# A change to a kernel

A Trainium2 kernel in raw Bass. Each change is traced through the code before it is run; then its result is given, and at the end why.

## The inputs

From the reference program:

~~~python
kernel_name = 'mk_metaformer_d1_conv_nchw768_r4_ed4381'
~~~

The reference program's inputs, by name, type and shape:

~~~text
x: float32 [8, 192, 16, 16]
L0_conv_Wq: float32 [192, 192]
L0_conv_Wk: float32 [192, 192]
L0_conv_Wv: float32 [192, 192]
L0_conv_Wo_w: float32 [192, 192]
L0_conv_Wo_b: float32 [192]
L0_conv_rel_pos_bias: float32 [12, 225]
L0_conv_rel_coords: int32 [64, 64]
L0_ffn_gate_w: float32 [192, 6]
L0_ffn_gate_b: float32 [6]
L0_ffn_w1: float32 [6, 192, 768]
L0_ffn_b1: float32 [6, 768]
L0_ffn_w2: float32 [6, 768, 192]
L0_ffn_b2: float32 [6, 192]
~~~

## The kernel

This version passes the check below. Parts that the changes do not touch are left out, as marked.

~~~python
import concourse.bass as bass
from concourse import mybir
from contextlib import ExitStack
import numpy as np
B, C, IMG = 8, 192, 16
WIN = 8
L = WIN * WIN
NH, HD = 12, 16
P = 128
N = B * IMG * IMG
NT = N // P
CH = C // 2
PAIRS = CH // (2 * HD)
E, F = 6, 768
FT = F // P
NREL = (2 * WIN - 1) ** 2
CAP = N + P
PADROW = E * CAP
NBLK = (2 * N + E * (P - 1)) // P
ROW = C + 2
SKIP = 1 << 20
EP = 8
PART = 3
PLACE = (0, 2, 1)
REST = C - P
NCH = 2 * E
EARLY = [("rest", 0), ("down", 0), ("rest", 1), ("down", 1), ("rest", 2), ("down", 2), ("rest", 3), ("down", 3),
# ... lines 28 to 30 left out
NPART = 2 * E + NCH
HW_F = F // 2
APART = (3, 5, 7, 9, 11, 13)
RC = 512
NSTEP = L * L // RC
MS = RC // L
GM = 14
NGRP = -(-L // GM)
# ... lines 39 to 45 stand in the diff
                  ("relrow", 2)):
    _at[_name] = (_n, _n + _w)
    _n += _w
NCONST = _n
def constants():
# ... lines 51 to 55 left out
    put("ident", np.eye(P))
    put("before", p[:, None] < p[None, :])
    put("parity", (p[:, None] // HD) % 2 == np.arange(2)[None, :])
# ... lines 59 to 127 stand in the diff
        gw_m = [xg[:, 0, CH:CG], xg[:, 1, 0:EP]]
        wo_c = [[pT[0:CH, 2 * n + k, 0:CH + k] for k in range(2)] for n in range(2)]
        crdi = qT[0:L, 0, 0:L].bitcast(i32)
        crdf = qT[0:L, 0, L:2 * L]
        crdc = qT[0:L, 1, 0:L // 2].bitcast(bf16)
# ... lines 133 to 136 left out
        padrow = row[1][1]
        rowin = [row[n][0] for n in range(2)]
# ... lines 139 to 143 left out
        seen = sb("seen", [P, E], bf16)
        slot_p = sb("slot_p", [P, 2, E])
# ... lines 146 to 169 stand in the diff
            a, b = (up_ps[:, 0, :], up_ps[:, 1, :]) if t.last() else (bank7, bank[3])
            return a[:, 0:3 * P], b[:, 0:3 * P]
        def gathered(m):
            g = m // GM
            at = up_ps[:, g, :] if g < 4 else bank[2][:, :]
# ... lines 175 to 177 left out
        def bank_y(par):
            return bank[1 + 2 * par]
# ... lines 180 to 185 left out
        ident = cst[:, slice(*_at["ident"])]
        before = cst[:, slice(*_at["before"])]
# ... lines 188 to 192 left out
        s_crd, s_gwl, s_wol, s_ones, s_eye = (sem(n) for n in ("s_crd", "s_gwl", "s_wol", "s_ones", "s_eye"))
        p_mean, v_gwm, p_woc, v_woc, p_wom, v_wom = (sem(n) for n in ("p_mean", "v_gwm", "p_woc", "v_woc", "p_wom", "v_wom"))
        s_xin = [sem("s_xin0"), sem("s_xin1")]
        s_raw1 = [sem("s_raw10"), sem("s_raw11")]
        s_raw2 = [sem("s_raw20"), sem("s_raw21")]
        s_set, s_rel, s_apart = sem("s_set"), sem("s_rel"), sem("s_apart")
        s_parts, s_rows = sem("s_parts"), sem("s_rows")
        s_cast, p_crd, p_bc, s_hot, p_gat, s_bias = (sem(n) for n in ("s_cast", "p_crd", "p_bc", "s_hot", "p_gat", "s_bias"))
        s_hi, s_lo = sem("s_hi"), sem("s_lo")
# ... lines 202 to 211 left out
        s_scat = [sem("s_scat0"), sem("s_scat1")]
        p_tot, v_tab, v_gate, a_gate, s_pad = (sem(n) for n in ("p_tot", "v_tab", "v_gate", "a_gate", "s_pad"))
        s_rowin = [sem("s_rowin0"), sem("s_rowin1")]
        p_bx, p_up, p_hT, p_dn = (sem(n) for n in ("p_bx", "p_up", "p_hT", "p_dn"))
        a_hi, a_gelu, a_ylow = (sem(n) for n in ("a_hi", "a_gelu", "a_ylow"))
# ... lines 217 to 222 stand in the diff
        s_out = sem("s_out")
        FIRST, LAST = -2, NT + 2
# ... lines 225 to 233 left out
            def after(self, k):
                return not self.fixed or self.n >= k
# ... lines 236 to 246 stand in the diff
        block = ctx.enter_context(nc.Block())
        @block.sync
        def _(sp):
            def load_x(t):
                if not t.there():
                    return
                if t.after(2):
                    sp.wait_ge(p_x, t.n - 1)
# ... lines 255 to 264 stand in the diff
                kind, m = EARLY[n]
                if m >= 2:
                    sp.wait_ge(s_lo, EARLY.index((kind, m - 2)) + 1)
                if kind == "rest":
# ... lines 269 to 290 left out
                load_early(n)
            load_x(Tile(0, 3))
# ... lines 293 to 299 stand in the diff
                    if isinstance(i, int) and i == 0:
                        sp.wait_ge(s_lo, EARLY.index(("down", 2)) + 1)
                    else:
                        sp.wait_ge(s_lo, NEARLY + 2 * i - 1)
                    load_down(DOWN0 + i, 0)
                if r == 1 and (not isinstance(i, int) or i < E):
                    if isinstance(i, int) and i == 0:
                        sp.wait_ge(s_lo, EARLY.index(("rest", 4)) + 1)
                    else:
                        sp.wait_ge(s_lo, NEARLY + 2 * i)
                    load_first(i)
            for s in range(0, 3):
# ... lines 312 to 318 stand in the diff
            with sp.Fori(LOOP_A, E - 1) as i:
                slot_(i, 0)
# ... lines 321 to 326 left out
            def load_rows(b, par):
                if not isinstance(b, int) or b >= 2:
                    sp.wait_ge(v_ring, b - 1)
                at = sp.value_load(off_i[0:1, bass.ds(b, 1)], min_val=0, max_val=PADROW)
                if isinstance(b, int) and b == 0:
# ... lines 332 to 346 stand in the diff
                sp.dma_start(back[:, 2 * b:2 * b + 2, :], made_v[b]).then_inc(s_back[b], 16)
            for b in range(B):
                sp.wait_ge(a_z, b + 1)
                sp.dma_start(out_v[b], oc[b]).then_inc(s_out, 16)
            sp.wait_ge(s_out, 16 * B)
        @block.gpsimd
        def _(pool):
            def rstd_of(t, ready, mv_, veps_, rstd_, g_v, g_r, eps):
                if not t.there():
                    return
                wait_apart(pool, ready, t.n + 1)
                pool.tensor_scalar(veps_[:, :], mv_[:, 1:2], eps, None, ALU.add).then_inc(g_v, 1)
# ... lines 359 to 369 stand in the diff
                                   w2s[:, bass.ds(c * (FT // 2), FT // 2), 0:C].bitcast(f32), ALU.subtract).then_inc(s_lo, 1)
            def early_lo(n):
                pool.wait_ge(s_hi, n + 1)
                kind, m = EARLY[n]
                if kind == "rest":
# ... lines 375 to 417 left out
            for s in range(NT, LAST + 1):
                slot_(s // 2, s % 2)
# ... lines 420 to 440 stand in the diff
            for k, a in enumerate((0, NREL - P)):
                act.dma_start(relraw[:, k, :], relT[a:a + P, :]).then_inc(s_const, 16)
# ... lines 443 to 491 left out
            def slot_(i, r):
# ... lines 493 to 512 left out
                    second_row(old)
                if now.fixed and now.n == 0:
# ... lines 515 to 522 stand in the diff
            def down_hi(c, par):
                act.activation(w2s[:, bass.ds(c * (FT // 2), FT // 2), 0:C], raw2[par][:, :, :], ACT.Copy).then_inc(s_hi, 1)
            def early_hi(n):
# ... lines 526 to 532 stand in the diff
            for n in range(2):
# ... lines 534 to 549 left out
            def gelu(b):
# ... lines 551 to 582 stand in the diff
            act.wait_ge(v_gate, 3)
            second_apart(APART[0])
            for b in range(B):
                if b + 1 < len(APART):
# ... lines 587 to 591 left out
        def _(dve):
            dve.memset(ones_f, 1.0)
            dve.memset(gw[:, :, E:EP], 0.0).then_inc(s_ones, 1)
            dve.memset(ones[:, :], 1.0)
# ... lines 596 to 602 stand in the diff
                    dve.memset(row[n][k][:, C:ROW], 0.0)
            dve.memset(gb[:, E:EP], NEG).then_inc(s_set, 1)
# ... lines 605 to 619 left out
            def rel_part(k):
                of = relrest[k - 2] if k >= 2 else relraw
# ... lines 622 to 628 left out
            for k in range(2):
                ins = dve.scalar_tensor_tensor(out=gw_m[k], in0=up_ps[0:CH, 3, 0:EP], scalar=-1.0 / C, in1=gw[:, k, :],
# ... lines 631 to 639 left out
            def bias_of(g):
                a, b = g * GM, min(L, (g + 1) * GM)
                at = up_ps[:, g, :] if g < 4 else bank[2][:, :]
# ... lines 643 to 815 left out
            def then(ins):
                step[0] += 1
                ins.then_inc(v_tab, 1)
                dve.wait_ge(v_tab, step[0])
            dve.wait_ge(s_table, 16)
            dve.wait_ge(p_tot, 1)
            dve.tensor_tensor(upto_f[:, :], bank[0][0:1, 0:E], region[0:1, :], ALU.subtract)
# ... lines 823 to 845 stand in the diff
            dve.wait_ge(v_gate, 1)
            dve.reciprocal(gates[:, 0, :], gtmp[:, :]).then_inc(v_gate, 1)
            dve.wait_ge(v_gate, 2)
            dve.tensor_tensor(gates[:, 1, :], gates[:, 1, :], gates[:, 0, :], ALU.mult).then_inc(v_gate, 1)
            dve.memset(xe[REST:REST + 2, :].bitcast(f32), 1.0)
            def x_parts(b, par):
                dve.wait_ge(p_bx, b + 1)
# ... lines 853 to 870 stand in the diff
                    dve.wait_ge(s_made[par], 16 * turn)
# ... lines 872 to 894 stand in the diff
                        dve.wait_ge(s_back[t // 2], 16)
# ... lines 896 to 911 left out
        def _(pe):
            def mm(o, a, b_, start=True, stop=True):
                return pe.matmul(o, a, b_, start=start, stop=stop)
# ... lines 915 to 958 left out
            def exponentials(t):
# ... lines 960 to 970 left out
                for x_ in range(NH // 2):
                    o = banks_pT(t)[x_ // 3][:, (x_ % 3) * P:(x_ % 3 + 1) * P]
                    at = 4 * (x_ % PAIRS) + 2 * (x_ // PAIRS)
# ... lines 974 to 985 left out
            def project(t, pieces=range(4)):
# ... lines 987 to 990 left out
                for piece in pieces:
                    w_sb, half = (wq, wk)[piece // 2], piece % 2
# ... lines 993 to 1098 left out
            for m in range(2):
                for k in range(2):
                    at = (2 * m + k) * P
# ... lines 1102 to 1119 left out
            def expert(b):
                return pe.value_load(exp_i[0:1, bass.ds(b, 1)], min_val=0, max_val=E - 1)
            def rows_in(b, par, done):
                pe.wait_ge(s_rowin[par], done)
                if not isinstance(b, int) or b >= 1:
                    pe.wait_ge(v_bx, b)
# ... lines 1126 to 1141 stand in the diff
                    pe.wait_ge(v_lo, 2 * b)
                for f in range(FT):
                    ins = pe.transpose(up_ps[:, 2 + f // 3, (f % 3) * P:(f % 3 + 1) * P], hid[:, f * P:(f + 1) * P], ident)
                ins.then_inc(p_hT, 1)
            def down(b, par, e):
                if not isinstance(b, int) or b >= 2:
                    pe.wait_ge(v_yrow, b - 1)
                at2 = e * (FT * 2 * C)
                w2f = w2s[:, :, :].rearrange("p a c -> p (a c)")
# ... lines 1151 to 1158 stand in the diff
            pe.wait_ge(s_lo, NPART)
            pe.wait_ge(s_rows, 16 * 2)
            e_now = expert(0)
# ... lines 1162 to 1181 stand in the diff
                parts = [z[t % 4]]
                if t not in APART:
                    pe.wait_ge(v_z, t + 1 - sum(u < t for u in APART))
# ... lines 1185 to 1195 left out
def kernel(x, L0_conv_Wq, L0_conv_Wk, L0_conv_Wv, L0_conv_Wo_w, L0_conv_Wo_b, L0_conv_rel_pos_bias,
# ... lines 1197 to 1199 left out
    c, table, places = constants()
# ... lines 1201 to 1213 left out
~~~

## The check

Each version is built for the chip and then run in the instruction-level simulator with its race detector on. The run must end, and the outputs must be finite and agree with the reference within bounds. A version can fail by a data race, a semaphore race, a deadlock, NaN or inf, wrong values, a read of memory that it has not written, or a refusal by the build. The simulator fills memory that was never written with NaN and refuses most reads of bytes that still belong to an earlier tile.

## Change 1, to the kernel above

~~~diff
--- before.py
+++ after.py
@@ -39,7 +39,12 @@
 NLOAD = 6
 CG = C // 2 + EP
 CW = C + EP
-TABLE = 11
+TABLE = 18
+SING, PAIR = 7, 15
+NUNIT = SING + PAIR
+PIECE = 3
+PW = F // PIECE
+WIDE = 2 * P
 _at = {}
 _n = 0
 for _name, _w in (("ident", P), ("before", P), ("parity", 2), ("experts", 2 * E), ("region", E),
@@ -59,69 +64,84 @@
     put("experts", np.tile(np.arange(E), 2)[None, :])
     put("region", (np.arange(E) * CAP)[None, :])
     put("relrow", np.stack([p, np.where(p >= 2 * P - NREL, p + NREL - P, -1)], 1))
-    table = np.concatenate([np.repeat(np.arange(NBLK), E), (np.arange(E)[None, :] <= np.arange(E)[:, None]).reshape(-1),
-                            np.arange(NBLK) * P]).astype(np.float32)[None, :]
+    unit = np.concatenate([np.arange(SING), np.arange(PAIR)])
+    table = np.concatenate([np.repeat(unit, E), (np.arange(E)[None, :] <= np.arange(E)[:, None]).reshape(-1),
+                            unit * np.repeat([P, WIDE], [SING, PAIR])]).astype(np.float32)[None, :]
     place = 2 * (p[:, None, None] + P * np.arange(NT)[None, :, None]) + np.arange(2)[None, None, :]
     places = np.concatenate([place.reshape(P, 2 * NT), np.full((P, 1), SKIP)], 1).astype(np.int32)
     return c, table, places
-def program(nc, x, wqT, wkT, wvT, woT, wo_b, relT, coords, gate_w, gate_b, w1, b1, w2, b2,
+def program(nc, x, wqT, wkT, wvT, woT, wo_b, relT, coords, gate_w, gate_b, w1_in, b1, w2_in, b2,
             const_d, table_d, place_d, out):
     f32, f32r, i32, u32 = mybir.dt.float32, mybir.dt.float32r, mybir.dt.int32, mybir.dt.uint32
     bf16 = mybir.dt.bfloat16
     ALU, ACT, AX = mybir.AluOpType, mybir.ActivationFunctionType, mybir.AxisListType
     NEG = -3.0e38
-    routed = nc.dram_tensor("routed", [PADROW + P, ROW], f32, kind="Internal").ap()
+    routed = nc.dram_tensor("routed", [PADROW + WIDE, ROW], f32, kind="Internal").ap()
     made = nc.dram_tensor("made", [2 * N, C], f32, kind="Internal").ap()
     with ExitStack() as ctx:
-        def sb(name, shape, dt=f32):
-            return ctx.enter_context(nc.sbuf_tensor(name, shape, dt))
+        def sb(name, shape, dt=f32, stage=ctx):
+            return stage.enter_context(nc.sbuf_tensor(name, shape, dt))
         def sem(name):
             return ctx.enter_context(nc.semaphore(name))
         cst = sb("cst", [P, NCONST])
         places = sb("places", [P, 2 * NT + 1], i32)
-        wq, wk, wv = (sb(n, [CH, 2, C]) for n in ("wq", "wk", "wv"))
-        wo = sb("wo", [CH + 1, 2, 2 * CG])
-        gw = sb("gw", [CH, 2, EP])
-        xg = sb("xg", [CH, 2, CG])
         gb, lg = sb("gb", [P, EP]), sb("lg", [P, EP])
-        w1h, w1m, w1l = (sb(n, [P, E, F], f32r) for n in ("w1h", "w1m", "w1l"))
-        w1e = sb("w1e", [REST + 2, E, F], f32r)
+        w1 = sb("w1all", [P, E, PIECE, 4, PW], f32r)
+        w1h, w1l, w1m = (w1[:, :, :, n, :] for n in range(3))
+        w1e = w1[0:REST + 2, :, :, 3, :]
         w2s = sb("w2s", [P, E * FT, 2 * C], f32r)
         b2all = sb("b2all", [P, E * C])
-        raw1 = [sb(f"raw1_{n}", [P, F]) for n in range(2)]
-        raw2 = [sb(f"raw2_{n}", [P, FT // 2, C]) for n in range(2)]
-        bias = sb("bias", [P, 2, NH, L], bf16)
-        eye = sb("eye", [P, P], bf16)
         ones = sb("ones", [P, P], bf16)
-        earlier = sb("earlier", [P, P], bf16)
         arena = sb("arena", [P, 4 * RC])
-        c_block = arena[0:1, 3 * RC:3 * RC + NBLK * E].rearrange("p (a b) -> p a b", a=NBLK)
-        c_upto = arena[0:1, 3 * RC + NBLK * E:3 * RC + NBLK * E + E * E].rearrange("p (a b) -> p a b", a=E)
-        c_row = arena[0:1, 3 * RC + (NBLK + E) * E:3 * RC + (NBLK + E) * E + NBLK]
-        c_all = arena[0:1, 3 * RC:3 * RC + (NBLK + E) * E + NBLK]
-        split = sb("split", [P, 4 * RC], f32r)
-        hTh = split[:, 0:F].rearrange("p (f t) -> p f t", f=FT)
-        hTl = split[:, F:2 * F].rearrange("p (f t) -> p f t", f=FT)
+        c_block = arena[0:1, 3 * RC:3 * RC + NUNIT * E].rearrange("p (a b) -> p a b", a=NUNIT)
+        c_upto = arena[0:1, 3 * RC + NUNIT * E:3 * RC + NUNIT * E + E * E].rearrange("p (a b) -> p a b", a=E)
+        c_row = arena[0:1, 3 * RC + (NUNIT + E) * E:3 * RC + (NUNIT + E) * E + NUNIT]
+        c_all = arena[0:1, 3 * RC:3 * RC + (NUNIT + E) * E + NUNIT]
         ytok = sb("ytok", [P, NT, 2 * CG])
-        b1raw = b2all[0:E, 0:F]
-        b1parts = [w1l[0:E, E - 1 - k, :] for k in range(2)]
-        xin = [sb("xin", [CH, 2, P]), arena[0:CH, RC:RC + 2 * P].rearrange("p (k n) -> p k n", k=2)]
-        xpad = sb("xpad", [P, ROW])
+        with ExitStack() as attention:
+            def early(name, shape, dt=f32):
+                return sb(name, shape, dt, attention)
+            wq, wk, wv = (early(n, [CH, 2, C]) for n in ("wq", "wk", "wv"))
+            wo = early("wo", [CH + 1, 2, 2 * CG])
+            gw = early("gw", [CH, 2, EP])
+            xg = early("xg", [CH, 2, CG])
+            raw1 = [early(f"raw1_{n}", [P, F]) for n in range(2)]
+            raw2 = [early(f"raw2_{n}", [P, FT // 2, C]) for n in range(2)]
+            bias = early("bias", [P, 2, NH, L], bf16)
+            eye = early("eye", [P, P], bf16)
+            earlier = early("earlier", [P, P], bf16)
+            xin0 = early("xin", [CH, 2, P])
+            xpad = early("xpad", [P, ROW])
+            xnT = early("xnT", [CH, 2, P])
+            qT = early("qT", [CH, 2, P])
+            kbd = early("kbd", [CH, 2, 2, 2, L])
+            vbd = [early(f"vbd{n}", [P, 2, NH // 2, 2, HD + 1]) for n in range(2)]
+            soft = early("soft", [P, 3 * NH * L])
+            oT = early("oT", [CH + 1, 2, P])
+            osb = early("osb", [P, C])
+        with ExitStack() as experts_stage:
+            def late(name, shape, dt=f32):
+                return sb(name, shape, dt, experts_stage)
+            fix = late("fix", [P, PIECE, 4, PW], f32r)
+            xh, xl, xm, xe = (late(n, [P, WIDE], f32r) for n in ("xh", "xl", "xm", "xe"))
+            hTh, hTl = (late(n, [P, FT, WIDE], f32r) for n in ("hTh", "hTl"))
+            wide = late("wide", [P, FT, WIDE])
+            ylow = [late(f"ylow{n}", [P, C]) for n in range(2)]
+        with ExitStack() as end:
+            z = [sb(f"z{n}", [P, C], f32, end)[:, :] for n in range(4)]
+            apart = [sb(f"apart{n}", [P, C], f32, end)[:, :] for n in range(len(APART))]
+            oc_more = [sb(f"oc{n}", [CH, 2, 2 * P], f32, end) for n in range(4)]
+        hid = wide[:, 0:3, :].rearrange("p a b -> p (a b)")
+        b1raw = b2all[0:E, 0:F].rearrange("e (q c) -> e q c", q=PIECE)
+        b1parts = [w1l[0:E, E - 1 - k, :, :] for k in range(2)]
+        xin = [xin0, arena[0:CH, RC:RC + 2 * P].rearrange("p (k n) -> p k n", k=2)]
         xn = xpad[:, 0:C]
-        xnT = sb("xnT", [CH, 2, P])
-        qT = sb("qT", [CH, 2, P])
-        kbd = sb("kbd", [CH, 2, 2, 2, L])
-        vbd = [sb(f"vbd{n}", [P, 2, NH // 2, 2, HD + 1]) for n in range(2)]
-        soft = sb("soft", [P, 3 * NH * L])
         prob = [soft[:, n * NH * L:(n + 1) * NH * L].rearrange("p (h m) -> p h m", h=NH) for n in range(2)]
         pT = soft[:, 2 * NH * L:3 * NH * L].rearrange("p (a b) -> p a b", a=NH // 2)
         hot = [ytok[:, 4:NT, :].rearrange("p a c -> p (a c)").bitcast(bf16)[:, 0:L * L].rearrange("p (m l) -> p m l", m=L),
                soft[:, :].bitcast(bf16)[:, 0:L * L].rearrange("p (m l) -> p m l", m=L)]
-        hid = pT[:, :, :].rearrange("p a b -> p (a b)")
-        oT = sb("oT", [CH + 1, 2, P])
         rmax = sb("rmax", [P, NH])
         inv = sb("inv", [P, NH])
-        osb = sb("osb", [P, C])
         relraw, *relrest = (osb[:, n * 2 * NH:(n + 1) * 2 * NH].rearrange("p (k h) -> p k h", k=2) for n in range(3))
         rel3 = osb[:, 6 * NH:9 * NH].bitcast(bf16).rearrange("p (k h t) -> p k h t", k=2, t=3)
         ones_f = xnT[0:CH, 0, 0:CH]
@@ -146,24 +166,23 @@
         slot = [sb(f"slot{n}", [P, 2], i32) for n in range(2)]
         gates = sb("gates", [P, 2, NT])
         gtmp = sb("gtmp", [P, NT])
-        tot_i, nb_i = (sb(n, [1, E], i32) for n in ("tot_i", "nb_i"))
-        tot_f, nb_f, last_f, upto_f, hop = (sb(n, [1, E]) for n in ("tot_f", "nb_f", "last_f", "upto_f", "hop"))
-        lead = sb("lead", [1, E + 1])
-        tri = arena[0:1, 0:E * E].rearrange("p (a b) -> p a b", a=E)
-        past, past_n = (arena[0:1, n * RC:n * RC + NBLK * E].rearrange("p (a b) -> p a b", a=NBLK) for n in (1, 2))
-        exp_f, base_f, off_f = (sb(n, [1, NBLK]) for n in ("exp_f", "base_f", "off_f"))
-        exp_i, off_i = (sb(n, [1, NBLK], i32) for n in ("exp_i", "off_i"))
-        xh, xl, xm, xe = (split[:, 2 * F + n * P:2 * F + (n + 1) * P] for n in range(4))
-        ylow = [prob[n][:, 6:9, :].rearrange("p a b -> p (a b)") for n in range(2)]
+        tot_i, nb_i, two_i = (sb(n, [1, E], i32) for n in ("tot_i", "nb_i", "two_i"))
+        tot_f, nb_f, two_f, upto_f, room, swap = (sb(n, [1, E]) for n in ("tot_f", "nb_f", "two_f", "upto_f", "room", "swap"))
+        upto_two = sb("upto_two", [1, E])
+        count_of, last_of, hop_of = ([sb(f"{n}{k}", [1, E]) for k in range(2)] for n in ("count_of", "last_of", "hop_of"))
+        lead_of = [sb(f"lead_of{k}", [1, E + 1]) for k in range(2)]
+        tri = [arena[0:1, k * E * E:(k + 1) * E * E].rearrange("p (a b) -> p a b", a=E) for k in range(3)]
+        past, past_n = (arena[0:1, n * RC:n * RC + NUNIT * E].rearrange("p (a b) -> p a b", a=NUNIT) for n in (1, 2))
+        exp_f, base_f, off_f = (sb(n, [1, NUNIT]) for n in ("exp_f", "base_f", "off_f"))
+        exp_i, off_i = (sb(n, [1, NUNIT], i32) for n in ("exp_i", "off_i"))
         ring = sb("ring", [P, NBLK], i32)
         dest = [sb(f"dest{n}", [P, 1], i32) for n in range(2)]
-        free = [arena[:, n * 4 * P:(n + 1) * 4 * P] for n in range(4)] + [bias[:, :, :, :].bitcast(f32).rearrange("p t a b -> p (t a b)"), hid, raw1[0], raw1[1]]
-        oc = [part[0:CH, 0:4 * P].rearrange("p (k n) -> p k n", k=2) for part in free]
+        free = [arena[:, n * 4 * P:(n + 1) * 4 * P] for n in range(4)]
+        oc = [part[0:CH, 0:4 * P].rearrange("p (k n) -> p k n", k=2) for part in free] + [part[:, :, :] for part in oc_more]
         back = w2s[:, 0:NT, :].bitcast(f32)
-        apart = [raw2[n % 2].rearrange("p f c -> p (f c)")[:, n // 2 * C:(n // 2 + 1) * C] for n in range(6)]
-        z = [prob[n % 2][:, n // 2 * 3:n // 2 * 3 + 3, :].rearrange("p a b -> p (a b)") for n in range(4)]
         bank = [ctx.enter_context(nc.psum_tensor(f"bank{n}", [P, 512], f32)) for n in range(4)]
         up_ps = ctx.enter_context(nc.psum_tensor("up_ps", [P, 4, 512], f32))
+        up_flat = up_ps[:, 0:2, :].rearrange("p n c -> p (n c)")[:, 0:F]
         s_ps = up_ps[:, 0:3, 0:2 * P]
         bank7 = up_ps[:, 3, :]
         def banks_pT(t):
@@ -217,6 +236,8 @@
         v_lo, v_bxh, v_bx, v_ring, v_yrow = (sem(n) for n in ("v_lo", "v_bxh", "v_bx", "v_ring", "v_yrow"))
         s_b2, g_b2 = sem("s_b2"), sem("g_b2")
         s_made = [sem("s_made0"), sem("s_made1")]
+        s_fix = [sem(f"s_fix{n}") for n in range(PIECE)]
+        p_wup, a_wgelu, a_whi, v_wlo, p_wdn = (sem(n) for n in ("p_wup", "a_wgelu", "a_whi", "v_wlo", "p_wdn"))
         s_back = [sem(f"s_back{n}") for n in range(B)]
         s_table = sem("s_table")
         v_z1, v_z, p_z, a_z, a_apart, v_lone = (sem(n) for n in ("v_z1", "v_z", "p_z", "a_z", "a_apart", "v_lone"))
@@ -236,11 +257,15 @@
         def wait_apart(eng, semaphore, value):
             eng.wait_ge(semaphore, value)
             eng.sem_inc(s_apart, 1)
+        def pieces(ap):
+            return ap.rearrange("p (q c) -> p q c", q=PIECE)
+        def piece_of(part, e):
+            return part[:, bass.ds(e, 1), :, :].rearrange("p a q c -> p (a q) c")
         def windows(ap):
             return ap.rearrange("p (i w j) -> p w i j", i=WIN, w=2)
         def windowed(ap):
             return ap.rearrange("p (w i j) -> p w i j", w=2, i=WIN)
-        w2_v = w2.rearrange("e (k f p) n -> (e k) p f n", k=2, p=P)
+        w2_v = w2_in.rearrange("e (k f p) n -> (e k) p f n", k=2, p=P)
         x_v = x.rearrange("b (k p) h w -> b p k (h w)", p=CH)
         out_v = out.rearrange("b (k p) h w -> b p k (h w)", p=CH)
         made_v = made.rearrange("(b t p k) c -> b p t (k c)", b=B, p=P, k=2)
@@ -255,10 +280,10 @@
                 sp.dma_start(xin[t.par][:, :, :], x_v[bass.ds(t.pair, 1), :, :, t.par * P:(t.par + 1) * P]
                              .rearrange("b p k n -> (b p) k n")).then_inc(s_xin[t.par], 16)
             def load_first(e):
-                sp.dma_start(raw1[0][:, :], w1[bass.ds(e, 1), 0:P, :].rearrange("a p f -> (a p) f")).then_inc(s_raw1[0], 16)
+                sp.dma_start(raw1[0][:, :], w1_in[bass.ds(e, 1), 0:P, :].rearrange("a p f -> (a p) f")).then_inc(s_raw1[0], 16)
             def load_rest(e):
                 for n in range(2):
-                    sp.dma_start(raw1[e % 2][n * REST:(n + 1) * REST, :], w1[e, P:C, :]).then_inc(s_raw1[e % 2], 16)
+                    sp.dma_start(raw1[e % 2][n * REST:(n + 1) * REST, :], w1_in[e, P:C, :]).then_inc(s_raw1[e % 2], 16)
             def load_down(c, par):
                 sp.dma_start(raw2[par][:, :, :], w2_v[bass.ds(c, 1), :, :, :].rearrange("a p f n -> (a p) f n")).then_inc(s_raw2[par], 16)
             def load_early(n):
@@ -293,7 +318,8 @@
             sp.wait_ge(g_dst, 3)
             sp.dma_start(routed[0:PADROW, :].rearrange("(e r) c -> r e c", e=E)[0:P, :, :],
                          padrow[:, :].unsqueeze(1).to_broadcast([P, E, ROW])).then_inc(s_pad, 16)
-            sp.dma_start(routed[PADROW:PADROW + P, :], padrow[:, :]).then_inc(s_pad, 16)
+            sp.dma_start(routed[PADROW:PADROW + WIDE, :].rearrange("(e r) c -> r e c", e=2),
+                         padrow[:, :].unsqueeze(1).to_broadcast([P, 2, ROW])).then_inc(s_pad, 16)
             def slot_(i, r):
                 load_x(Tile(i, r + 4))
                 if r == 0 and (not isinstance(i, int) or DOWN0 + i < NCH):
@@ -312,7 +338,7 @@
                 slot_(s // 2, s % 2)
             sp.wait_ge(s_parts, 2)
             for k in range(2):
-                sp.dma_start(w1e[REST + k:REST + k + 1, :, :].bitcast(f32),
+                sp.dma_start(w1e[REST + k:REST + k + 1, :, :, :].bitcast(f32),
                              b1parts[k].bitcast(f32)).then_inc(s_rows, 16)
             for s in range(3, 2 * LOOP_A):
                 slot_(s // 2, s % 2)
@@ -332,15 +358,37 @@
                     for n in range(2):
                         sp.wait_ge(s_scat[n], 32 * (NT // 2))
                 sp.dma_start(rowin[par][:, :], routed[bass.ds(at, P), :]).then_inc(s_rowin[par], 16)
+            def load_weights(p):
+                e = sp.value_load(exp_i[0:1, bass.ds(p + SING, 1)], min_val=0, max_val=E - 1)
+                for q in range(PIECE):
+                    if not isinstance(p, int) or p >= 1:
+                        sp.wait_ge(p_wup, PIECE * p - (PIECE - 1 - q))
+                    sp.dma_start(fix[:, q, 0:3, :].rearrange("p s c -> p (s c)").bitcast(f32),
+                                 w1[:, bass.ds(e, 1), q, 0:3, :].rearrange("p a s c -> p (a s c)").bitcast(f32)).then_inc(s_fix[q], 16)
+                    sp.dma_start(fix[0:REST + 2, q, 3, :].bitcast(f32),
+                                 w1e[:, bass.ds(e, 1), q, :].rearrange("p a c -> p (a c)").bitcast(f32)).then_inc(s_fix[q], 16)
+            def load_pair(p):
+                sp.wait_ge(v_ring, SING + 2 * p)
+                at = sp.value_load(off_i[0:1, bass.ds(p + SING, 1)], min_val=0, max_val=PADROW)
+                for n in range(2):
+                    sp.dma_start(rowin[n][:, :], routed[bass.ds(at + n * P, P), :]).then_inc(s_rowin[n], 16)
             sp.wait_ge(s_pad, 16 * 2)
             sp.wait_ge(v_tab, TABLE)
             load_rows(0, 0)
             load_rows(1, 1)
-            with sp.Fori(1, NBLK // 2) as i:
-                load_rows(2 * i, 0)
-                load_rows(2 * i + 1, 1)
-            if NBLK % 2:
-                load_rows(NBLK - 1, 0)
+            sp.wait_ge(s_lo, NPART)
+            sp.wait_ge(s_rows, 16 * 2)
+            load_weights(0)
+            for b in range(2, SING):
+                load_rows(b, b % 2)
+            load_pair(0)
+            load_pair(1)
+            load_weights(1)
+            load_pair(2)
+            with sp.Fori(2, PAIR - 1) as p:
+                load_weights(p)
+                load_pair(p + 1)
+            load_weights(PAIR - 1)
             for n in range(2):
                 sp.wait_ge(s_made[n], 16 * ((NBLK + 1 - n) // 2))
             for b in range(B):
@@ -359,11 +407,10 @@
                 pool.wait_ge(g_v, t.n + 1)
                 pool.tensor_tensor(rstd_[:, :], veps_[:, :], half_neg[:, :], ALU.pow).then_inc(g_r, 1)
             def first_lo(e):
-                pool.tensor_tensor(w1l[:, bass.ds(e, 1), :].rearrange("p a f -> p (a f)"), raw1[0][:, :],
-                                   w1h[:, bass.ds(e, 1), :].rearrange("p a f -> p (a f)").bitcast(f32),
+                pool.tensor_tensor(piece_of(w1l, e), pieces(raw1[0][:, :]), piece_of(w1h, e).bitcast(f32),
                                    ALU.subtract).then_inc(s_lo, 1)
             def rest_lo(e):
-                pool.tensor_tensor(w1e[0:REST, e, :], raw1[e % 2][0:REST, :], w1m[0:REST, e, :].bitcast(f32),
+                pool.tensor_tensor(w1e[0:REST, e, :, :], pieces(raw1[e % 2][0:REST, :]), w1m[0:REST, e, :, :].bitcast(f32),
                                    ALU.subtract).then_inc(s_lo, 1)
             def down_lo(c, par):
                 pool.tensor_tensor(w2s[:, bass.ds(c * (FT // 2), FT // 2), C:2 * C], raw2[par][:, :, :],
@@ -420,21 +467,23 @@
             bound = pool.to_reg(2 * N - 1)
             pool.wait_ge(v_tab, TABLE)
             pool.wait_ge(s_b2, 16)
-            def add_b2(b, par):
-                e = pool.value_load(exp_i[0:1, bass.ds(b, 1)], min_val=0, max_val=E - 1)
+            def add_b2(b, par, e):
                 pool.wait_ge(a_ylow, b + 1)
                 pool.tensor_tensor(ylow[par][:, :], ylow[par][:, :], b2all[:, bass.ds(e * C, C)], ALU.add).then_inc(g_b2, 1)
             def store_rows(b, par):
-                add_b2(b, par)
                 wait_apart(pool, v_yrow, b + 1)
                 pool.indirect_dma_start(
                     out=made[:, :], out_offset=bass.IndirectOffsetOnAxis(ap=dest[par][:, :], axis=0),
                     in_=yrow[par][:, 0:C], in_offset=None, bounds_check=bound, oob_is_err=False).then_inc(s_made[par], 16)
-            with pool.Fori(0, NBLK // 2) as i:
-                store_rows(2 * i, 0)
-                store_rows(2 * i + 1, 1)
-            if NBLK % 2:
-                store_rows(NBLK - 1, 0)
+            for b in range(SING):
+                add_b2(b, b % 2, pool.value_load(exp_i[0:1, b:b + 1], min_val=0, max_val=E - 1))
+                store_rows(b, b % 2)
+            with pool.Fori(0, PAIR) as p:
+                e_pair = pool.value_load(exp_i[0:1, bass.ds(p + SING, 1)], min_val=0, max_val=E - 1)
+                for n in range(2):
+                    add_b2(2 * p + SING + n, n, e_pair)
+                for n in range(2):
+                    store_rows(2 * p + SING + n, n)
         @block.scalar
         def _(act):
             act.dma_start(cst[:, :], const_d).then_inc(s_const, 16)
@@ -515,8 +564,7 @@
                     early_hi(9)
                 if r == 0 and (not isinstance(i, int) or 1 <= i <= E):
                     act.wait_ge(s_raw1[0], 16 * E + 16 * i)
-                    act.activation(w1h[:, bass.ds(i - 1, 1), :].rearrange("p a f -> p (a f)"), raw1[0][:, :],
-                                   ACT.Copy).then_inc(s_hi, 1)
+                    act.activation(piece_of(w1h, i - 1), pieces(raw1[0][:, :]), ACT.Copy).then_inc(s_hi, 1)
                 if r == 1 and (not isinstance(i, int) or 0 <= i and DOWN0 + i < NCH):
                     act.wait_ge(s_raw2[0], 16 * DOWN0 // 2 + 16 * (i + 1))
                     down_hi(DOWN0 + i, 0)
@@ -526,7 +574,7 @@
                 kind, m = EARLY[n]
                 if kind == "rest":
                     act.wait_ge(s_raw1[m % 2], 32 * (m // 2 + 1))
-                    act.activation(w1m[:, m, :], raw1[m % 2][:, :], ACT.Copy).then_inc(s_hi, 1)
+                    act.activation(w1m[:, m, :, :], pieces(raw1[m % 2][:, :]), ACT.Copy).then_inc(s_hi, 1)
                 else:
                     act.wait_ge(s_raw2[m % 2], 16 * (m // 2 + 1))
                     down_hi(m, m % 2)
@@ -551,32 +599,50 @@
                 act.wait_ge(p_up, b + 1)
                 if not isinstance(b, int) or b >= 1:
                     act.wait_ge(p_hT, b)
-                act.activation(hid.rearrange("p (n c) -> p n c", n=2), up_ps[:, 0:2, 0:HW_F], ACT.Gelu).then_inc(a_gelu, 1)
+                act.activation(hid, up_flat, ACT.Gelu).then_inc(a_gelu, 1)
             def hi(b):
                 act.wait_ge(p_hT, b + 1)
                 if not isinstance(b, int) or b >= 1:
                     act.wait_ge(p_dn, b)
                 for n in range(2):
-                    act.activation(hTh[:, 3 * n:3 * n + 3, :], up_ps[:, 2 + n, 0:3 * P].rearrange("p (a b) -> p a b", a=3),
+                    act.activation(hTh[:, 3 * n:3 * n + 3, 0:P], up_ps[:, 2 + n, 0:3 * P].rearrange("p (a b) -> p a b", a=3),
                                    ACT.Copy).then_inc(a_hi, 1)
             def ylow_(b, par):
                 act.wait_ge(p_dn, b + 1)
                 if not isinstance(b, int) or b >= 2:
                     act.wait_ge(v_yrow, b - 1)
                 act.activation(ylow[par][:, :], bank_y(par)[:, C:2 * C], ACT.Copy).then_inc(a_ylow, 1)
-            def blk(b, par):
+            def wide_gelu(p, q):
+                act.wait_ge(p_wup, PIECE * p + q + 1)
+                if not isinstance(p, int) or p >= 1:
+                    act.wait_ge(v_wlo, PIECE * p - (PIECE - 1 - q))
+                act.activation(wide[:, 2 * q:2 * q + 2, :], up_ps[:, q, :].rearrange("p (f t) -> p f t", f=2),
+                               ACT.Gelu).then_inc(a_wgelu, 1)
+            def wide_hi(p, q):
+                act.wait_ge(a_wgelu, PIECE * p + q + 1)
+                act.activation(hTh[:, 2 * q:2 * q + 2, :], wide[:, 2 * q:2 * q + 2, :], ACT.Copy).then_inc(a_whi, 1)
+            def wide_low(p):
+                act.wait_ge(p_wdn, p + 1)
+                for n in range(2):
+                    act.wait_ge(v_yrow, 2 * p + SING - 1 + n)
+                    act.activation(ylow[n][:, :], bank_y(n)[:, C:2 * C], ACT.Copy).then_inc(a_ylow, 1)
+            gelu(0)
+            for b in range(SING - 1):
                 hi(b)
-                if not isinstance(b, int) or b + 1 < NBLK:
-                    gelu(b + 1)
-                ylow_(b, par)
-            gelu(0)
-            blk(0, 0)
-            blk(1, 1)
-            with act.Fori(1, (NBLK - 1) // 2) as i:
-                blk(2 * i, 0)
-                blk(2 * i + 1, 1)
-            for b in range((NBLK - 1) // 2 * 2, NBLK):
-                blk(b, b % 2)
+                gelu(b + 1)
+                ylow_(b, b % 2)
+            hi(SING - 1)
+            for q in range(PIECE):
+                wide_gelu(0, q)
+            ylow_(SING - 1, (SING - 1) % 2)
+            for q in range(PIECE):
+                wide_hi(0, q)
+            with act.Fori(1, PAIR) as p:
+                wide_low(p - 1)
+                for q in range(PIECE):
+                    wide_gelu(p, q)
+                    wide_hi(p, q)
+            wide_low(PAIR - 1)
             def second_apart(t):
                 act.wait_ge(s_back[t // 2], 16)
                 act.activation(apart[APART.index(t)], back[:, t, C:2 * C], ACT.Copy, scale=gates[:, 1, t:t + 1]).then_inc(a_apart, 1)
@@ -596,7 +662,8 @@
             dve.memset(oT[CH:CH + 1, :, :], 1.0)
             dve.memset(half_neg[:, :], -0.5)
             dve.memset(bias[L:P, 1, :, :], 0.0)
-            dve.memset(lead[:, :], 0.0)
+            for k in range(2):
+                dve.memset(lead_of[k][:, :], 0.0)
             for n in range(2):
                 dve.memset(vbd[n][:, :, :, :, :], 0.0)
                 for k in range(2):
@@ -823,23 +890,50 @@
             then(dve.scalar_tensor_tensor(out=tot_f[:, :], in0=bank[0][0:1, 0:E], scalar=-1.0, in1=region[0:1, :],
                                           op0=ALU.add, op1=ALU.subtract))
             then(dve.tensor_copy(tot_i[:, :], tot_f[:, :]))
-            then(dve.tensor_scalar(nb_i[:, :], tot_i[:, :], 7, None, ALU.arith_shift_right))
-            then(dve.tensor_copy(nb_f[:, :], nb_i[:, :]))
-            nbb = nb_f[:, :].unsqueeze(1)
-            dve.tensor_tensor(tri[:, :, :], c_upto, nbb.to_broadcast([1, E, E]), ALU.mult)
-            dve.tensor_scalar(hop[:, :], nb_f[:, :], -float(P), float(CAP), ALU.mult, ALU.add)
-            then(dve.scalar_tensor_tensor(out=lead[:, 0:E], in0=nb_f[:, :], scalar=-float(P), in1=upto_f[:, :],
+            dve.tensor_scalar(nb_i[:, :], tot_i[:, :], 7, None, ALU.arith_shift_right)
+            then(dve.tensor_scalar(two_i[:, :], tot_i[:, :], 8, None, ALU.arith_shift_right))
+            dve.tensor_copy(nb_f[:, :], nb_i[:, :])
+            then(dve.tensor_copy(two_f[:, :], two_i[:, :]))
+            dve.scalar_tensor_tensor(out=lead_of[0][:, 0:E], in0=nb_f[:, :], scalar=-float(P), in1=upto_f[:, :],
+                                     op0=ALU.mult, op1=ALU.add)
+            then(dve.tensor_tensor(tri[2], c_upto, two_f[:, :].unsqueeze(1).to_broadcast([1, E, E]), ALU.mult))
+            then(dve.tensor_reduce(upto_two[:, :], tri[2], AX.X, ALU.add))
+            then(dve.tensor_tensor(room[:, :], two_f[:, :], upto_two[:, :], ALU.subtract))
+            then(dve.tensor_scalar(swap[:, :], room[:, :], upto_two[:, E - 1:E], -float(PAIR), ALU.add, ALU.add))
+            then(dve.scalar_tensor_tensor(out=room[:, :], in0=swap[:, :], scalar=0.0, in1=two_f[:, :], op0=ALU.max, op1=ALU.min))
+            then(dve.tensor_tensor(count_of[1][:, :], two_f[:, :], room[:, :], ALU.subtract))
+            then(dve.scalar_tensor_tensor(out=count_of[0][:, :], in0=count_of[1][:, :], scalar=-2.0, in1=nb_f[:, :],
                                           op0=ALU.mult, op1=ALU.add))
-            dve.tensor_reduce(last_f[:, :], tri[:, :, :], AX.X, ALU.add)
-            then(dve.tensor_tensor(hop[:, :], hop[:, :], lead[:, 0:E], ALU.subtract))
-            dve.tensor_tensor(past[:, :, :], c_block, last_f[:, :].unsqueeze(1).to_broadcast([1, NBLK, E]), ALU.is_ge)
-            then(dve.tensor_tensor(hop[:, :], hop[:, :], lead[:, 1:E + 1], ALU.add))
+            dve.scalar_tensor_tensor(out=lead_of[1][:, 0:E], in0=count_of[0][:, :], scalar=float(P), in1=lead_of[0][:, 0:E],
+                                     op0=ALU.mult, op1=ALU.add)
+            for k in range(2):
+                dve.tensor_tensor(tri[k], c_upto, count_of[k][:, :].unsqueeze(1).to_broadcast([1, E, E]), ALU.mult)
+            for k in range(2):
+                ins = dve.tensor_scalar(hop_of[k][:, :], count_of[k][:, :], -float((P, WIDE)[k]), float(CAP), ALU.mult, ALU.add)
+            then(ins)
+            for k in range(2):
+                dve.tensor_reduce(last_of[k][:, :], tri[k], AX.X, ALU.add)
+            for k in range(2):
+                ins = dve.tensor_tensor(hop_of[k][:, :], hop_of[k][:, :], lead_of[k][:, 0:E], ALU.subtract)
+            then(ins)
+            part = [slice(0, SING), slice(SING, NUNIT)]
+            for k, n in enumerate((SING, PAIR)):
+                dve.tensor_tensor(past[:, part[k], :], c_block[:, part[k], :],
+                                  last_of[k][:, :].unsqueeze(1).to_broadcast([1, n, E]), ALU.is_ge)
+            for k in range(2):
+                ins = dve.tensor_tensor(hop_of[k][:, :], hop_of[k][:, :], lead_of[k][:, 1:E + 1], ALU.add)
+            then(ins)
             dve.tensor_reduce(exp_f[:, :], past[:, :, :], AX.X, ALU.add)
-            then(dve.tensor_tensor(past_n[:, :, :], past[:, :, :], hop[:, :].unsqueeze(1).to_broadcast([1, NBLK, E]), ALU.mult))
+            for k, n in enumerate((SING, PAIR)):
+                ins = dve.tensor_tensor(past_n[:, part[k], :], past[:, part[k], :],
+                                        hop_of[k][:, :].unsqueeze(1).to_broadcast([1, n, E]), ALU.mult)
+            then(ins)
             dve.tensor_scalar(exp_i[:, :], exp_f[:, :], float(E - 1), None, ALU.min)
             then(dve.tensor_reduce(base_f[:, :], past_n[:, :, :], AX.X, ALU.add))
-            then(dve.scalar_tensor_tensor(out=off_f[:, :], in0=base_f[:, :], scalar=lead[:, 0:1], in1=c_row,
-                                          op0=ALU.add, op1=ALU.add))
+            for k in range(2):
+                ins = dve.scalar_tensor_tensor(out=off_f[:, part[k]], in0=base_f[:, part[k]], scalar=lead_of[k][:, 0:1],
+                                               in1=c_row[:, part[k]], op0=ALU.add, op1=ALU.add)
+            then(ins)
             then(dve.tensor_scalar(off_i[:, :], off_f[:, :], float(PADROW), None, ALU.min))
             dve.wait_ge(a_gate, 1)
             dve.tensor_scalar(gtmp[:, :], gates[:, 1, :], 1.0, None, ALU.add).then_inc(v_gate, 1)
@@ -853,18 +947,41 @@
                 if not isinstance(b, int) or b >= 1:
                     dve.wait_ge(p_up, b)
                 first, rest = bank[0][:, 0:P], bank[0][0:REST, P:2 * P]
-                dve.tensor_copy(xh, first)
+                dve.tensor_copy(xh[:, 0:P], first)
+                dve.tensor_copy(xe[0:REST, 0:P], rest)
+                dve.tensor_copy(xm[0:REST, 0:P], rest).then_inc(v_bxh, 1)
+                dve.tensor_copy(ring[:, bass.ds(b, 1)], rowin[par][:, C:C + 1].bitcast(i32)).then_inc(v_ring, 1)
+                dve.wait_ge(v_bxh, b + 1)
+                dve.tensor_tensor(xl[:, 0:P], first, xh[:, 0:P].bitcast(f32), ALU.subtract)
+                dve.tensor_tensor(xm[REST:P, 0:P], rest, xm[0:REST, 0:P].bitcast(f32), ALU.subtract).then_inc(v_bx, 1)
+            def wide_high(p):
+                dve.wait_ge(p_bx, p + SING + 1)
+                if isinstance(p, int) and p == 0:
+                    dve.wait_ge(p_up, SING)
+                else:
+                    dve.wait_ge(p_wup, PIECE * p)
+                first, rest = bank[0][:, 0:WIDE], bank[0][0:REST, WIDE:2 * WIDE]
+                dve.tensor_copy(xh[:, :], first)
                 dve.tensor_copy(xe[0:REST, :], rest)
                 dve.tensor_copy(xm[0:REST, :], rest).then_inc(v_bxh, 1)
-                dve.tensor_copy(ring[:, bass.ds(b, 1)], rowin[par][:, C:C + 1].bitcast(i32)).then_inc(v_ring, 1)
-                dve.wait_ge(v_bxh, b + 1)
-                dve.tensor_tensor(xl, first, xh.bitcast(f32), ALU.subtract)
+                for n in range(2):
+                    dve.tensor_copy(ring[:, bass.ds(2 * p + SING + n, 1)], rowin[n][:, C:C + 1].bitcast(i32)).then_inc(v_ring, 1)
+            def wide_rest(p):
+                first, rest = bank[0][:, 0:WIDE], bank[0][0:REST, WIDE:2 * WIDE]
+                dve.wait_ge(v_bxh, p + SING + 1)
+                dve.tensor_tensor(xl[:, :], first, xh[:, :].bitcast(f32), ALU.subtract)
                 dve.tensor_tensor(xm[REST:P, :], rest, xm[0:REST, :].bitcast(f32), ALU.subtract).then_inc(v_bx, 1)
+            def wide_lo(p, q):
+                dve.wait_ge(a_whi, PIECE * p + q + 1)
+                if not isinstance(p, int) or p >= 1:
+                    dve.wait_ge(p_wdn, p)
+                dve.tensor_tensor(hTl[:, 2 * q:2 * q + 2, :], wide[:, 2 * q:2 * q + 2, :],
+                                  hTh[:, 2 * q:2 * q + 2, :].bitcast(f32), ALU.subtract).then_inc(v_wlo, 1)
             def lo(b):
                 for n in range(2):
                     dve.wait_ge(a_hi, 2 * b + n + 1)
-                    dve.tensor_tensor(hTl[:, 3 * n:3 * n + 3, :], up_ps[:, 2 + n, 0:3 * P].rearrange("p (a b) -> p a b", a=3),
-                                      hTh[:, 3 * n:3 * n + 3, :].bitcast(f32), ALU.subtract).then_inc(v_lo, 1)
+                    dve.tensor_tensor(hTl[:, 3 * n:3 * n + 3, 0:P], up_ps[:, 2 + n, 0:3 * P].rearrange("p (a b) -> p a b", a=3),
+                                      hTh[:, 3 * n:3 * n + 3, 0:P].bitcast(f32), ALU.subtract).then_inc(v_lo, 1)
             def y_out(b, par, turn):
                 dve.wait_ge(g_b2, b + 1)
                 if not isinstance(b, int) or b >= 2:
@@ -872,23 +989,36 @@
                 dve.wait_ge(v_ring, b + 1)
                 dve.tensor_copy(dest[par][:, :], ring[:, bass.ds(b, 1)])
                 dve.tensor_tensor(yrow[par][:, 0:C], bank_y(par)[:, 0:C], ylow[par][:, :], ALU.add).then_inc(v_yrow, 1)
+            def wide_out(p):
+                for n in range(2):
+                    y_out(2 * p + SING + n, n, p + (SING + 1 - n) // 2)
             x_parts(0, 0)
             x_parts(1, 1)
-            def blk(b, par, turn):
+            for b in range(SING):
                 lo(b)
-                if not isinstance(b, int) or b + 2 < NBLK:
-                    x_parts(b + 2, par)
-                if not isinstance(b, int) or b >= 1:
-                    y_out(b - 1, 1 - par, turn)
-            blk(0, 0, 0)
-            blk(1, 1, 0)
-            blk(2, 0, 0)
-            with dve.Fori(1, (NBLK - 3) // 2) as i:
-                blk(2 * i + 1, 1, i)
-                blk(2 * i + 2, 0, i)
-            for b in range((NBLK - 3) // 2 * 2 + 1, NBLK):
-                blk(b, b % 2, (b - 1) // 2)
-            y_out(NBLK - 1, (NBLK - 1) % 2, (NBLK - 1) // 2)
+                if b + 2 < SING:
+                    x_parts(b + 2, b % 2)
+                else:
+                    wide_high(b + 2 - SING)
+                    wide_rest(b + 2 - SING)
+                if b >= 1:
+                    y_out(b - 1, 1 - b % 2, (b - 1) // 2)
+            y_out(SING - 1, (SING - 1) % 2, (SING - 1) // 2)
+            for q in range(PIECE):
+                wide_lo(0, q)
+            def wide_blk(p, more):
+                wide_out(p - 1)
+                for q in range(PIECE - 1):
+                    wide_lo(p, q)
+                if more:
+                    wide_high(p + 1)
+                wide_lo(p, PIECE - 1)
+                if more:
+                    wide_rest(p + 1)
+            with dve.Fori(1, PAIR - 1) as p:
+                wide_blk(p, True)
+            wide_blk(PAIR - 1, False)
+            wide_out(PAIR - 1)
             def gated(t, k):
                 if k == 0:
                     if t % 2 == 0:
@@ -1126,16 +1256,52 @@
                 pe.transpose(bank[0][:, 0:P], rowin[par][:, 0:P], ident)
                 ins = pe.transpose(bank[0][0:REST, P:2 * P], rowin[par][:, P:C], ident)
                 ins.then_inc(p_bx, 1)
+            products = [(xh, 0, P), (xl, 0, P), (xh, 1, P), (xm, 2, P), (xe, 3, REST + 2)]
             def up(b, e):
                 pe.wait_ge(v_bx, b + 1)
                 if not isinstance(b, int) or b >= 1:
                     pe.wait_ge(a_gelu, b)
-                products = [(xh, w1h, P), (xl, w1h, P), (xh, w1l, P), (xm, w1m, P), (xe, w1e, REST + 2)]
+                for q in range(PIECE):
+                    for k, (part, of, rows) in enumerate(products):
+                        w_e = w1[0:rows].rearrange("p a q s c -> p (a q s c)")[:, bass.ds((e * PIECE + q) * 4 * PW + of * PW, PW)]
+                        ins = mm(up_ps[:, q // 2, q % 2 * PW:(q % 2 + 1) * PW], part[0:rows, 0:P], w_e, start=k == 0,
+                                 stop=k == len(products) - 1)
+                ins.then_inc(p_up, 1)
+            def wide_up(p):
+                pe.wait_ge(v_bx, p + SING + 1)
+                for q in range(PIECE):
+                    pe.wait_ge(s_fix[q], 32 * p + 32)
+                    if not isinstance(p, int) or p >= 1:
+                        pe.wait_ge(a_wgelu, PIECE * p - (PIECE - 1 - q))
+                    elif q == 2:
+                        pe.wait_ge(v_lo, 2 * SING)
+                    for f in range(2):
+                        for k, (part, of, rows) in enumerate(products):
+                            ins = mm(up_ps[:, q, f * WIDE:(f + 1) * WIDE], fix[0:rows, q, of, f * P:(f + 1) * P],
+                                     part[0:rows, :], start=k == 0, stop=k == len(products) - 1)
+                    ins.then_inc(p_wup, 1)
+            def wide_rows(p):
                 for n in range(2):
-                    for k, (part, w_sb, rows) in enumerate(products):
-                        w_e = w_sb[0:rows, :, :].rearrange("p a f -> p (a f)")[:, bass.ds(e * F + n * HW_F, HW_F)]
-                        ins = mm(up_ps[:, n, 0:HW_F], part[0:rows, :], w_e, start=k == 0, stop=k == len(products) - 1)
-                ins.then_inc(p_up, 1)
+                    pe.wait_ge(s_rowin[n], 16 * p + 16 * ((SING + 1 - n) // 2 + 1))
+                pe.wait_ge(v_bx, p + SING)
+                for n in range(2):
+                    pe.transpose(bank[0][:, n * P:(n + 1) * P], rowin[n][:, 0:P], ident)
+                    ins = pe.transpose(bank[0][0:REST, WIDE + n * P:WIDE + (n + 1) * P], rowin[n][:, P:C], ident)
+                ins.then_inc(p_bx, 1)
+            def wide_down(p):
+                e = pe.value_load(exp_i[0:1, bass.ds(p + SING, 1)], min_val=0, max_val=E - 1)
+                w2f = w2s[:, :, :].rearrange("p a c -> p (a c)")
+                pe.wait_ge(v_yrow, 2 * p + SING)
+                for f in range(FT):
+                    if f % 2 == 0:
+                        pe.wait_ge(v_wlo, PIECE * p + f // 2 + 1)
+                    at = e * (FT * 2 * C) + f * 2 * C
+                    for n in range(2):
+                        mm(bank_y(n)[:, 0:2 * C], hTh[:, f, n * P:(n + 1) * P], w2f[:, bass.ds(at, 2 * C)], start=f == 0,
+                           stop=False)
+                        ins = mm(bank_y(n)[:, 0:C], hTl[:, f, n * P:(n + 1) * P], w2f[:, bass.ds(at, C)], start=False,
+                                 stop=f == FT - 1)
+                ins.then_inc(p_wdn, 1)
             def hidT(b):
                 pe.wait_ge(a_gelu, b + 1)
                 if not isinstance(b, int) or b >= 1:
@@ -1151,8 +1317,8 @@
                 for f in range(FT):
                     if f % 3 == 0:
                         pe.wait_ge(v_lo, 2 * b + f // 3 + 1)
-                    mm(bank_y(par)[:, 0:2 * C], hTh[:, f, :], w2f[:, bass.ds(at2 + f * 2 * C, 2 * C)], start=f == 0, stop=False)
-                    ins = mm(bank_y(par)[:, 0:C], hTl[:, f, :], w2f[:, bass.ds(at2 + f * 2 * C, C)], start=False,
+                    mm(bank_y(par)[:, 0:2 * C], hTh[:, f, 0:P], w2f[:, bass.ds(at2 + f * 2 * C, 2 * C)], start=f == 0, stop=False)
+                    ins = mm(bank_y(par)[:, 0:C], hTl[:, f, 0:P], w2f[:, bass.ds(at2 + f * 2 * C, C)], start=False,
                              stop=f == FT - 1)
                 ins.then_inc(p_dn, 1)
             pe.wait_ge(v_tab, TABLE)
@@ -1162,20 +1328,24 @@
             rows_in(0, 0, 16)
             up(0, e_now)
             rows_in(1, 1, 16)
-            def blk(b, par, nxt, done):
+            for b in range(SING):
                 hidT(b)
-                if nxt >= 1:
+                if b + 1 < SING:
                     up(b + 1, expert(b + 1))
-                if nxt >= 2:
-                    rows_in(b + 2, par, done)
-                down(b, par, expert(b))
-            blk(0, 0, 2, 32)
-            blk(1, 1, 2, 32)
-            with pe.Fori(1, (NBLK - 2) // 2) as i:
-                blk(2 * i, 0, 2, 16 * i + 32)
-                blk(2 * i + 1, 1, 2, 16 * i + 32)
-            for b in range((NBLK - 2) // 2 * 2, NBLK):
-                blk(b, b % 2, min(2, NBLK - 1 - b), 16 * (b // 2) + 32)
+                else:
+                    wide_up(0)
+                if b + 2 < SING:
+                    rows_in(b + 2, b % 2, 16 * (b // 2) + 32)
+                else:
+                    wide_rows(b + 2 - SING)
+                down(b, b % 2, expert(b))
+            with pe.Fori(0, PAIR - 2) as p:
+                wide_down(p)
+                wide_up(p + 1)
+                wide_rows(p + 2)
+            wide_down(PAIR - 2)
+            wide_up(PAIR - 1)
+            wide_down(PAIR - 1)
             for t in range(NT):
                 if t % 2 == 0 and t >= 4:
                     pe.wait_ge(a_z, t // 2 - 1)
~~~

### Trace

1. The diff, in order.
- Constants: `TABLE` 11 to 18; `SING, PAIR = 7, 15`, `NUNIT` 22, `PIECE` 3, `PW` 256, `WIDE` 256; table rows in units.
- `routed` gets `WIDE` pad rows. `sb` gains `stage`.
- SBUF: `w1` becomes one 5-D tensor; groups `attention`, `experts_stage` and `end` each open and close an ExitStack; aliases `hid`, `oc`, `z`, `apart` move.
- Small tensors `rmax`, `inv`, the routing rows, `ring` and `dest` are allocated after the groups.
- Semaphores `s_fix`, `p_wup`, `a_wgelu`, `a_whi`, `v_wlo`, `p_wdn`.
- SP: weight loads in pieces, `load_weights`, `load_pair`. Pool: split views, `add_b2` per unit. ACT: `wide_gelu`, `wide_hi`, `wide_low`. DVE: new routing arithmetic, `wide_high/rest/lo/out`. PE: `up` in three pieces, `wide_up`, `wide_rows`, `wide_down`.

2. Do the units cover every block? N = 2048, so `NBLK` = (4096 + 762)//128 = 37 = 7 + 2*15. `nb_i` shifts by 7 and `two_i` by 8, so `two` = floor(nb/2). `swap` is the sum of `two` from this expert on, minus 15; clamped to [0, two] it turns S - 15 pairs into singles. For S = 16, 17, 18 the odd experts number at most 5, 3, 1, giving singles 5+2, 3+4, 1+6 = 7. For S at most 15, singles are at most 6. This closes.

3. Does `TABLE = 18` match the `then` calls? tot_f 1, tot_i 2, two_i 3, two_f 4, tri[2] 5, upto_two 6, room 7, swap 8, room 9, count 1 10, count 0 11, hop 12, 13, 14, past_n 15, base 16, off_f 17, off_i 18. `lead_of[1]` is written before step 12 and read after it; `last_of` is written before step 13's `then` and read after. The count matches. The table takes 132 + 36 + 22 = 190 floats, below 512.

4. Are unused offsets safe? After all hops the sum reaches `PADROW` plus unit steps, and `ALU.min` clamps to `PADROW`. A pair reads 256 rows from there, all written by the SP pad DMA, and `routed` has `PADROW + WIDE` rows. Closed.

5. Handover at blocks 5 and 6. DVE at b=5 runs `wide_high(0)`, waiting `p_bx` 8, which PE gives by `wide_rows(0)` at b=5. That needs `s_rowin[0]` at 16*5 = 80: singles 0, 2, 4, 6 and pair 0 make five loads. For pair 1 the value is 96, and `load_pair(1)` waits `v_ring` 9, reached by `wide_high(0)`. `wide_up(0)` waits `v_lo` 14, reached by `lo(6)`, before DVE waits `p_bx` 9. No cycle.

6. Steady loop, p=2. PE runs `wide_down(1)`, `wide_up(2)`, `wide_rows(3)`. `wide_up(2)` waits `v_bx` 10, given by `wide_rest(2)` in DVE's `wide_blk(1)`; `wide_down(1)` needs `v_wlo` 6, given just before. `wide_out(0)` gives `v_yrow` 9, which `wide_down(1)` waits for. `wide_gelu(2, 0)` waits `v_wlo` 4, so `wide` piece 0 is free. Last trip: `wide_down(14)` follows `wide_up(14)`, `v_wlo` ends at 45. No count fails.

7. PSUM. `wide_rows` fills `bank[0]` with 256 + 256 floats, exactly 2 KiB. `wide_up` fills one bank per piece; its two halves are separate groups, one finished before the other's `start`, so the cleared bits spoil no partial sum. `bank_y(n)` uses 384 floats. `up_ps` bank 2 was read by `hi(6)` and `lo(6)`, covered by `v_lo`.

8. Is `fix` protected? Piece q for p waits `p_wup` at 3p - (2 - q), which marks the earlier use of that piece. `wide_up` waits 32p + 32, and the next load of that piece is issued only after that wait was met. Closed.

9. SBUF groups, in bytes per partition. attention: wq/wk/wv 4608, wo 1664, gw 64, xg 832, raw1 6144, raw2 4608, bias 3072, eye and earlier 512, xin 1024, xpad 776, xnT and qT 2048, kbd 2048, vbd 3264, soft 9216, oT 1024, osb 768: 41672. Experts: fix 12288, x parts 4096, hTh/hTl 12288, wide 6144, ylow 1536: 36352. end: 3072 + 4608 + 8192 = 15872. Resident above them: w1 73728, w2s 55296, b2all 4608, arena 8192, ytok 13312, besides ones, cst and places. That is 155136 before the last three. With all groups side by side: 249032, over the usable space of about 208 KiB. The layout can only fit if closing a group returns its bytes, as leaving an `sbuf_tensor` context does.

10. Are stage overlaps ordered? `fix` covers wq up to raw1; `load_weights(0)` comes after `v_tab` 18 and `s_lo` NPART. `xh`, `xl`, `xm`, `xe` cover the end of raw1 and raw2; PE waits `s_lo` NPART before `rows_in(0)`, so `x_parts(0)` is late enough. The `xe` memset follows the routing chain; the Pool reads of raw2 before it are in partly left-out lines. `end` is used after `s_back`. These mostly close.

11. What lies where the small tensors are placed? After `oc_more` the `end` stack closes, and the printed lines then run without a gap to `rmax = sb("rmax", [P, NH])` and `inv = sb("inv", [P, NH])`, both on `ctx`. At that moment all three groups are closed, and the free space begins where attention began, at `wq`. No allocation holds the 41672 bytes. So `rmax` and `inv` (48 bytes each) take the first bytes of `wq`, and `seen`, `slot_p`, `gates`, `exp_i`, `off_i`, `ring` and `dest` go on over the following tensors.

12. Could the lifetimes be disjoint anyway? `wq` is a resident weight: `project` reads `(wq, wk)` for every tile. `rmax` and `inv` are softmax scratch by name and size, though their write lines are left out. Visible cases suffice: startup writes `half_neg` and `row[n][k][:, C:ROW]` on DVE while constant and weight loads run on DMA queues; `slot_p` and `seen` serve routing during the same tiles. The allocations of `half_neg` and `row` are in left-out lines, so their exact bytes cannot be named, but `seen` and `slot_p` are allocated below the groups. No semaphore orders the startup writes with the weight loads, since the code treats them as separate memory.

13. Later stage: `fix` starts at the same base and is 12288 bytes long. `load_weights(0)` writes it by DMA for all 128 partitions, while `exp_i`, `off_i`, `ring` and `dest`, allocated after the groups, are live; SP reads `off_i` for the next `load_rows`, and PE reads `exp_i`. Nothing orders that DMA write with PE's first `expert(b)` reads: PE increments nothing for them that SP waits on before `load_weights(0)`, and PE waits on no `s_fix` before them. This holds whatever the attention scratch does, for any placement that fills the freed space from its start.

14. Could placement avoid it? Keeping the groups' bytes reserved contradicts step 9, where the total would not fit and the build would refuse. Reuse among the groups without reuse for the later allocations has no printed support; the Trainium skill does not say how addresses are picked.

15. Weighing. Routing, counts, banks and the wide pipeline close. The leading fault is the small tensors allocated on `ctx` after the groups close, sharing bytes with attention weights and later with `fix`. It would be met early, as unordered accesses to the same SBUF bytes by DMA and engines; wrong values follow behind it. A refusal for space is the lesser alternative. The forecast is a data race, with a reserve for the allocator.

Verdict before the run: it fails with a data race (chance of passing: 27 in 100).

### Result

The version failed with a data race.

~~~text
RaceCondition: Single-core race (core 0)
WRITE(wo) without proper synchronization with prior op WRITE(lead_of0) which is DVE instruction #7, but this WRITE is only synchronized with DVE instructions through #0. The current op is SDMA packets on HWDGE queue of SP (qSPDynamicHW) engines 0,1,2,3,4,5,6,7,8,9,10,11,12,13,14,15 (#3 on engine 0).
Prior Instruction I-1630 : DVE Memset out=[dt.float32@lead_of0_set:[[7, 1], [1, 7]]] mode=Const constant=0 
Current Instruction I-55 :  SP DMACopy out=[dt.float32@wo_set:[[416, 96], [208, 2], [1, 96]]] in=[dt.float32@in_woT_set:[[192, 96], [18432, 2], [1, 96]]] queue=qSPDynamicHW mode=Copy oob_is_err=True cce_op=AluOpType.bypass single_packet=False ant_dge_precooked=True  update:S[s_wol]+=16
~~~

## Trying a fix

Step 11 found this fault. `lead_of0`, allocated on `ctx` after the groups close, shares bytes with `wo`: DVE #7 clears it while the SP load #3 writes `wo`, ordered only after DVE #0. Keeping the largest group open under the later tensors separates them.

~~~diff
--- before.py
+++ after.py
@@ -99,4 +99,16 @@
         c_all = arena[0:1, 3 * RC:3 * RC + (NUNIT + E) * E + NUNIT]
         ytok = sb("ytok", [P, NT, 2 * CG])
+        with ExitStack() as experts_stage:
+            def late(name, shape, dt=f32):
+                return sb(name, shape, dt, experts_stage)
+            fix = late("fix", [P, PIECE, 4, PW], f32r)
+            xh, xl, xm, xe = (late(n, [P, WIDE], f32r) for n in ("xh", "xl", "xm", "xe"))
+            hTh, hTl = (late(n, [P, FT, WIDE], f32r) for n in ("hTh", "hTl"))
+            wide = late("wide", [P, FT, WIDE])
+            ylow = [late(f"ylow{n}", [P, C]) for n in range(2)]
+        with ExitStack() as end:
+            z = [sb(f"z{n}", [P, C], f32, end)[:, :] for n in range(4)]
+            apart = [sb(f"apart{n}", [P, C], f32, end)[:, :] for n in range(len(APART))]
+            oc_more = [sb(f"oc{n}", [CH, 2, 2 * P], f32, end) for n in range(4)]
         with ExitStack() as attention:
             def early(name, shape, dt=f32):
@@ -120,16 +132,5 @@
             oT = early("oT", [CH + 1, 2, P])
             osb = early("osb", [P, C])
-        with ExitStack() as experts_stage:
-            def late(name, shape, dt=f32):
-                return sb(name, shape, dt, experts_stage)
-            fix = late("fix", [P, PIECE, 4, PW], f32r)
-            xh, xl, xm, xe = (late(n, [P, WIDE], f32r) for n in ("xh", "xl", "xm", "xe"))
-            hTh, hTl = (late(n, [P, FT, WIDE], f32r) for n in ("hTh", "hTl"))
-            wide = late("wide", [P, FT, WIDE])
-            ylow = [late(f"ylow{n}", [P, C]) for n in range(2)]
-        with ExitStack() as end:
-            z = [sb(f"z{n}", [P, C], f32, end)[:, :] for n in range(4)]
-            apart = [sb(f"apart{n}", [P, C], f32, end)[:, :] for n in range(len(APART))]
-            oc_more = [sb(f"oc{n}", [CH, 2, 2 * P], f32, end) for n in range(4)]
+            ctx.enter_context(attention.pop_all())
         hid = wide[:, 0:3, :].rearrange("p a b -> p (a b)")
         b1raw = b2all[0:E, 0:F].rearrange("e (q c) -> e q c", q=PIECE)
~~~

The expert and end groups return their bytes before `attention` takes them, and `pop_all` hands `attention` to `ctx`. Its 41672 bytes exceed 36352 and 15872, so later tensors lie above all three. The old `split` took 8192 bytes that are now free, so the total should fit. The remaining risk is a hidden race between stages: the `xe` memset over `raw2` or the first `fix` load, whose ordering partly rests on left-out lines. Chance of passing: 76 in 100.

The patched version passed the check.

The run confirms that no reported race is left once the later tensors lie above all three groups, and that the layout builds; it was not run on a chip. The patch cures the fault and adds no wait. It moves the order of allocation and keeps the 41672 bytes of `attention` held to the end, shared only with the other two groups. The stage overlaps that the forecast feared drew no report. Their ordering rests in part on left-out lines, so there the run alone vouches for it.

## Why change 1 failed

Names may share released bytes only where the uses of one are ordered after the uses of the other; between engines, or an engine and a DMA, that order has to come from semaphore waits, explicit drains or barriers. The rule comes from the code, which enters each `nc.sbuf_tensor` on a stack that closes, and from the message. Before the change every tensor stayed on `ctx`, so none shared bytes by release.

A chip would be harmed too: engines and DMA queues are unordered without a semaphore (the Trainium skill's overview), so the memset could overwrite loaded weights.

The trace in hindsight. The forecast was right, and by the right cause. Step 11 decided it, with the byte counts of step 9.

Step 12 missed the reported pair, though `dve.memset(lead_of[k][:, :], 0.0)` is printed, and leaned on `half_neg` and `row`, whose allocations are left out. Step 2's rounding and step 10's ordering also rest on left-out lines. Step 14 asked for a layout that reuses bytes among the groups but not for later allocations and found no support for one; the patched version is such a layout, reached by the order of allocation. Step 13's second fault, `fix` over `exp_i`, is likely but no run reported it; the patched version removes that overlap too.

To carry over. When a change puts SBUF tensors into scopes that close while their handles stay in use, list every allocation made afterwards on the outer stack. For each, check either that it lies outside the released bytes, as it does here when the largest group is still held beneath it, or that its uses are all ordered after, or all before, those of each tensor it overlaps.
